# Causal masking of the transposed self-attention scores moved from a TensorE mask matmul to a GpSimd select on the exponentials, with the related constants, semaphores and schedule

A Trainium2 kernel in raw Bass, reviewed for correctness before it was run.

## The reference

~~~python
import numpy as np
import jax
import jax.numpy as jnp
def _softmax(x, axis=-1):
    return jax.nn.softmax(x, axis=axis)
def _gelu(x):
    return jax.nn.gelu(x, approximate=True)
def _silu(x):
    return jax.nn.silu(x)
def _sigmoid(x):
    return jax.nn.sigmoid(x)
def _layernorm(x, axis=-1, eps=1e-05):
    m = jnp.mean(x, axis=axis, keepdims=True)
    v = jnp.var(x, axis=axis, keepdims=True)
    return (x - m) / jnp.sqrt(v + eps)
def _scatter_add(tgt, idx, src, axis=0):
    return tgt.at[idx].add(src)
def _segment_sum(src, seg, n):
    return jax.ops.segment_sum(src, seg, n)
kernel_name = 'mk_decoder_preln_d1_seqx_r4_c7528b'
def setup_inputs(seed: int=0):
    np.random.seed(seed)
    _w = jnp.asarray
    def _rec_inputs():
        import jax
        import jax.numpy as jnp
        _rk = jax.random.key(seed)
        x = -0.0002928 + 1 * jax.random.normal(jax.random.fold_in(_rk, 1), (4, 1024, 256), jnp.float32)
        _lenS = 1024 - jax.random.randint(jax.random.fold_in(_rk, 7), (4,), 0, max(1, 1024 // 4) + 1, jnp.int32)
        _lenS2 = 77 - jax.random.randint(jax.random.fold_in(_rk, 8), (4,), 0, max(1, 77 // 4) + 1, jnp.int32)
        _ctx_1024P = jax.random.normal(jax.random.fold_in(_rk, 11), (4, 16, 256), jnp.float32)
        _ctx_1024c = jax.random.dirichlet(jax.random.fold_in(_rk, 511), 0.3 * jnp.ones((16,), jnp.float32), (4, 77))
        _ctx_1024t = jnp.einsum('bsk,bkd->bsd', _ctx_1024c, _ctx_1024P)
        _ctx_1024t = _ctx_1024t * jax.lax.rsqrt(jnp.mean(jnp.square(_ctx_1024t)) + 1e-12) * 0.953939
        ctx_1024 = -1.39393e-06 + 0.999914 * (_ctx_1024t + 0.3 * jax.random.normal(jax.random.fold_in(_rk, 611), (4, 77, 256), jnp.float32))
        _validS = jnp.arange(1024)[None, :] < _lenS[:, None]
        _validS2 = jnp.arange(77)[None, :] < _lenS2[:, None]
        _causal = jnp.tril(jnp.ones((1024, 1024), dtype=bool))
        mask_BxSxS2_bk1 = jnp.broadcast_to(_validS2[:, None, :], (4, 1024, 77))
        return (x, ctx_1024, mask_BxSxS2_bk1)
    x, ctx_1024, mask_BxSxS2_bk1 = _rec_inputs()
    def _L0_attn_setup():
        import jax, jax.numpy as jnp
        import numpy as np
        D_MODEL = 256
        N_HEADS = 16
        HEAD_DIM = D_MODEL // N_HEADS
        MAX_SHIFT = HEAD_DIM // 2
        BATCH, SEQ = (2, 512)
        def _forward(x, Wq, bq, Wk, bk, Wv, bv, Wo, bo, W_cross, shift_weights, gate):
            b, s, _ = x.shape
            H, hd = (W_cross.shape[0], W_cross.shape[1])
            ms = shift_weights.shape[1]
            Q = (x @ Wq.T + bq).reshape(b, s, H, hd)
            K = (x @ Wk.T + bk).reshape(b, s, H, hd)
            V = (x @ Wv.T + bv).reshape(b, s, H, hd)
            Qt = jnp.einsum('bqhf,hfg->bqhg', Q, W_cross)
            scores_cross = jnp.einsum('bqhd,bkhd->bhqk', Qt, K)
            f = jnp.arange(hd)[:, None]
            g = jnp.arange(hd)[None, :]
            tau = g - f
            valid = (tau >= 0) & (tau < ms)
            M = jnp.where(valid[None], shift_weights[:, jnp.clip(tau, 0, ms - 1)], 0.0)
            K_mixed = jnp.einsum('hfg,bkhg->bkhf', M, K)
            scores_conv = jnp.einsum('bqhf,bkhf->bhqk', Q, K_mixed)
            gt = jax.nn.sigmoid(gate).reshape(1, H, 1, 1)
            scale = hd ** (-0.5)
            scores = (gt * scores_cross + (1.0 - gt) * scores_conv) * scale
            causal = jnp.tril(jnp.ones((s, s), dtype=bool))
            scores = jnp.where(causal[None, None], scores, -jnp.inf)
            attn = jax.nn.softmax(scores, axis=-1)
            out = jnp.einsum('bhqk,bkhd->bqhd', attn, V).reshape(b, s, H * hd)
            return out @ Wo.T + bo
        key = jax.random.key(seed)
        ks = jax.random.split(key, 12)
        s = 0.02
        x = jax.random.normal(ks[0], (BATCH, SEQ, D_MODEL), dtype=jnp.float32)
        Wq = jax.random.normal(ks[1], (D_MODEL, D_MODEL), dtype=jnp.float32) * s
        bq = jnp.zeros((D_MODEL,), jnp.float32)
        Wk = jax.random.normal(ks[2], (D_MODEL, D_MODEL), dtype=jnp.float32) * s
        bk = jnp.zeros((D_MODEL,), jnp.float32)
        Wv = jax.random.normal(ks[3], (D_MODEL, D_MODEL), dtype=jnp.float32) * s
        bv = jnp.zeros((D_MODEL,), jnp.float32)
        Wo = jax.random.normal(ks[4], (D_MODEL, D_MODEL), dtype=jnp.float32) * s
        bo = jnp.zeros((D_MODEL,), jnp.float32)
        eye = jnp.broadcast_to(jnp.eye(HEAD_DIM, dtype=jnp.float32), (N_HEADS, HEAD_DIM, HEAD_DIM))
        W_cross = eye + 0.01 * jax.random.normal(ks[5], (N_HEADS, HEAD_DIM, HEAD_DIM), dtype=jnp.float32)
        decay = jnp.exp(-jnp.arange(MAX_SHIFT, dtype=jnp.float32) / (MAX_SHIFT / 4.0))
        shift_weights = jnp.broadcast_to(decay, (N_HEADS, MAX_SHIFT)).copy()
        gate = jnp.zeros((N_HEADS,), jnp.float32)
        return {'x': x, 'Wq': Wq, 'bq': bq, 'Wk': Wk, 'bk': bk, 'Wv': Wv, 'bv': bv, 'Wo': Wo, 'bo': bo, 'W_cross': W_cross, 'shift_weights': shift_weights, 'gate': gate}
    _L0_attn_all = _L0_attn_setup()
    _L0_attn_in = {k: v for k, v in _L0_attn_all.items() if k in ('Wq', 'bq', 'Wk', 'bk', 'Wv', 'bv', 'Wo', 'bo', 'W_cross', 'shift_weights', 'gate')}
    del _L0_attn_all
    def _L0_xattn_setup():
        import jax, jax.numpy as jnp
        import numpy as np
        EMBED_DIM = 256
        HEAD = 16
        DK = EMBED_DIM // HEAD
        B, S = (2, 512)
        NEG = -1000000000.0
        key = jax.random.key(seed)
        ks = jax.random.split(key, 8)
        d = {'query': jax.random.normal(ks[0], (B, S, EMBED_DIM), jnp.float32), 'key': jax.random.normal(ks[1], (B, S, EMBED_DIM), jnp.float32), 'value': jax.random.normal(ks[2], (B, S, EMBED_DIM), jnp.float32), 'masked': jax.random.randint(ks[3], (B, S, S), 0, 2).astype(bool), 'Wq': jax.random.normal(ks[4], (EMBED_DIM, EMBED_DIM), jnp.float32) / np.sqrt(EMBED_DIM), 'Wk': jax.random.normal(ks[5], (EMBED_DIM, EMBED_DIM), jnp.float32) / np.sqrt(EMBED_DIM), 'Wv': jax.random.normal(ks[6], (EMBED_DIM, EMBED_DIM), jnp.float32) / np.sqrt(EMBED_DIM), 'Wo': jax.random.normal(ks[7], (EMBED_DIM, EMBED_DIM), jnp.float32) / np.sqrt(EMBED_DIM)}
        return d
    _L0_xattn_all = _L0_xattn_setup()
    _L0_xattn_in = {k: v for k, v in _L0_xattn_all.items() if k in ('Wq', 'Wk', 'Wv', 'Wo')}
    del _L0_xattn_all
    def _L0_ffn_setup():
        import jax, jax.numpy as jnp
        import numpy as np
        DIM = 256
        HIDDEN = 768
        SCALE = 1.0 / 127.0
        def _dequant(w_int, dtype):
            return w_int.astype(dtype) * jnp.asarray(SCALE, dtype)
        key = jax.random.key(seed)
        k_x, k_g, k_u, k_d = jax.random.split(key, 4)
        x = jax.random.normal(k_x, (4, 512, DIM), dtype=jnp.float32)
        w_gate = jax.random.randint(k_g, (HIDDEN, DIM), -127, 128, dtype=jnp.int32)
        w_up = jax.random.randint(k_u, (HIDDEN, DIM), -127, 128, dtype=jnp.int32)
        w_down = jax.random.randint(k_d, (DIM, HIDDEN), -127, 128, dtype=jnp.int32)
        return {'x': x, 'w_gate': w_gate, 'w_up': w_up, 'w_down': w_down}
    _L0_ffn_all = _L0_ffn_setup()
    _L0_ffn_in = {k: v for k, v in _L0_ffn_all.items() if k in ('w_gate', 'w_up', 'w_down')}
    del _L0_ffn_all
    return {'x': x, 'ctx_1024': ctx_1024, 'mask_BxSxS2_bk1': mask_BxSxS2_bk1, 'L0_attn_Wq': _L0_attn_in['Wq'], 'L0_attn_bq': _L0_attn_in['bq'], 'L0_attn_Wk': _L0_attn_in['Wk'], 'L0_attn_bk': _L0_attn_in['bk'], 'L0_attn_Wv': _L0_attn_in['Wv'], 'L0_attn_bv': _L0_attn_in['bv'], 'L0_attn_Wo': _L0_attn_in['Wo'], 'L0_attn_bo': _L0_attn_in['bo'], 'L0_attn_W_cross': _L0_attn_in['W_cross'], 'L0_attn_shift_weights': _L0_attn_in['shift_weights'], 'L0_attn_gate': _L0_attn_in['gate'], 'L0_xattn_Wq': _L0_xattn_in['Wq'], 'L0_xattn_Wk': _L0_xattn_in['Wk'], 'L0_xattn_Wv': _L0_xattn_in['Wv'], 'L0_xattn_Wo': _L0_xattn_in['Wo'], 'L0_ffn_w_gate': _L0_ffn_in['w_gate'], 'L0_ffn_w_up': _L0_ffn_in['w_up'], 'L0_ffn_w_down': _L0_ffn_in['w_down']}
def reference(x, ctx_1024, mask_BxSxS2_bk1, L0_attn_Wq, L0_attn_bq, L0_attn_Wk, L0_attn_bk, L0_attn_Wv, L0_attn_bv, L0_attn_Wo, L0_attn_bo, L0_attn_W_cross, L0_attn_shift_weights, L0_attn_gate, L0_xattn_Wq, L0_xattn_Wk, L0_xattn_Wv, L0_xattn_Wo, L0_ffn_w_gate, L0_ffn_w_up, L0_ffn_w_down):
    import jax
    import jax.numpy as jnp
    def _L0_attn_ref(x, Wq, bq, Wk, bk, Wv, bv, Wo, bo, W_cross, shift_weights, gate):
        import jax, jax.numpy as jnp
        import numpy as np
        D_MODEL = 256
        N_HEADS = 16
        HEAD_DIM = D_MODEL // N_HEADS
        MAX_SHIFT = HEAD_DIM // 2
        BATCH, SEQ = (2, 512)
        def _forward(x, Wq, bq, Wk, bk, Wv, bv, Wo, bo, W_cross, shift_weights, gate):
            b, s, _ = x.shape
            H, hd = (W_cross.shape[0], W_cross.shape[1])
            ms = shift_weights.shape[1]
            Q = (x @ Wq.T + bq).reshape(b, s, H, hd)
            K = (x @ Wk.T + bk).reshape(b, s, H, hd)
            V = (x @ Wv.T + bv).reshape(b, s, H, hd)
            Qt = jnp.einsum('bqhf,hfg->bqhg', Q, W_cross)
            scores_cross = jnp.einsum('bqhd,bkhd->bhqk', Qt, K)
            f = jnp.arange(hd)[:, None]
            g = jnp.arange(hd)[None, :]
            tau = g - f
            valid = (tau >= 0) & (tau < ms)
            M = jnp.where(valid[None], shift_weights[:, jnp.clip(tau, 0, ms - 1)], 0.0)
            K_mixed = jnp.einsum('hfg,bkhg->bkhf', M, K)
            scores_conv = jnp.einsum('bqhf,bkhf->bhqk', Q, K_mixed)
            gt = jax.nn.sigmoid(gate).reshape(1, H, 1, 1)
            scale = hd ** (-0.5)
            scores = (gt * scores_cross + (1.0 - gt) * scores_conv) * scale
            causal = jnp.tril(jnp.ones((s, s), dtype=bool))
            scores = jnp.where(causal[None, None], scores, -jnp.inf)
            attn = jax.nn.softmax(scores, axis=-1)
            out = jnp.einsum('bhqk,bkhd->bqhd', attn, V).reshape(b, s, H * hd)
            return out @ Wo.T + bo
        return _forward(x, Wq, bq, Wk, bk, Wv, bv, Wo, bo, W_cross, shift_weights, gate)
    def _L0_xattn_ref(query, key, value, masked, Wq, Wk, Wv, Wo):
        import jax, jax.numpy as jnp
        import numpy as np
        EMBED_DIM = 256
        HEAD = 16
        DK = EMBED_DIM // HEAD
        B, S = (2, 512)
        NEG = -1000000000.0
        def split_heads(x):
            b, s, _ = x.shape
            return x.reshape(b, s, HEAD, DK).transpose(0, 2, 1, 3)
        q = split_heads(query @ Wq)
        k = split_heads(key @ Wk)
        v = split_heads(value @ Wv)
        scale = 1.0 / jnp.sqrt(jnp.asarray(DK, q.dtype))
        scores = jnp.einsum('bhqd,bhkd->bhqk', q, k) * scale
        scores = jnp.where(masked[:, None, :, :], NEG, scores)
        attn = jax.nn.softmax(scores, axis=-1)
        out = jnp.einsum('bhqk,bhkd->bhqd', attn, v)
        out = out.transpose(0, 2, 1, 3).reshape(query.shape[0], -1, EMBED_DIM)
        return out @ Wo
    def _L0_ffn_ref(x, w_gate, w_up, w_down):
        import jax, jax.numpy as jnp
        import numpy as np
        DIM = 256
        HIDDEN = 768
        SCALE = 1.0 / 127.0
        def _dequant(w_int, dtype):
            return w_int.astype(dtype) * jnp.asarray(SCALE, dtype)
        wg = _dequant(w_gate, x.dtype)
        wu = _dequant(w_up, x.dtype)
        wd = _dequant(w_down, x.dtype)
        gate = jnp.einsum('bsd,hd->bsh', x, wg)
        up = jnp.einsum('bsd,hd->bsh', x, wu)
        h = jax.nn.silu(gate) * up
        return jnp.einsum('bsh,dh->bsd', h, wd)
    x = x + _L0_attn_ref(_layernorm(x, axis=-1), L0_attn_Wq, L0_attn_bq, L0_attn_Wk, L0_attn_bk, L0_attn_Wv, L0_attn_bv, L0_attn_Wo, L0_attn_bo, L0_attn_W_cross, L0_attn_shift_weights, L0_attn_gate)
    x = x + _L0_xattn_ref(_layernorm(x, axis=-1), ctx_1024, ctx_1024, mask_BxSxS2_bk1, L0_xattn_Wq, L0_xattn_Wk, L0_xattn_Wv, L0_xattn_Wo)
    x = x + _L0_ffn_ref(_layernorm(x, axis=-1), L0_ffn_w_gate, L0_ffn_w_up, L0_ffn_w_down)
    return x
_drawn_inputs = setup_inputs
def setup_inputs(seed=0):
    import zlib
    import numpy as np
    out = dict(_drawn_inputs(seed))
    spreads = {'L0_attn_bq': (0.0, 0.8),
     'L0_attn_bk': (0.0, 0.8),
     'L0_attn_bv': (0.0, 0.1),
     'L0_attn_bo': (0.0, 0.1),
     'L0_attn_gate': (0.0, 0.8)}
    factors = {'L0_attn_Wq': 8.0,
     'L0_attn_Wk': 8.0,
     'L0_attn_Wv': 4.687,
     'L0_attn_W_cross': 8.0,
     'L0_attn_shift_weights': 8.0}
    for name, (base, spread) in spreads.items():
        noise = np.random.default_rng([zlib.crc32(name.encode()), seed]).standard_normal(out[name].shape)
        drawn = base * np.exp(spread * noise) if base else spread * noise
        out[name] = jnp.asarray(drawn.astype(out[name].dtype))
    for name, factor in factors.items():
        out[name] = (out[name] * factor).astype(out[name].dtype)
    return out
~~~

## The kernel before

This version passed the check below.

Parts that the change does not touch are left out, as marked.

~~~python
from contextlib import ExitStack
import concourse.bass as bass
from concourse import mybir
F32 = mybir.dt.float32
F32R = mybir.dt.float32r
BF16 = mybir.dt.bfloat16
I32 = mybir.dt.int32
U8 = mybir.dt.uint8
ALU = mybir.AluOpType
ACT = mybir.ActivationFunctionType
AX = mybir.AxisListType.X
P = 128
NEG = -1.0e30
EPS = 1e-5
HG = 4
SLOTS = 6
Q_RUNS = ((0, 0, 3), (3, 0, 2), (5, 0, 1))
K_RUNS = ((0, 0, 3), (3, 1, 2), (5, 2, 1))
def need(eng, semaphore, count):
    if count > 0:
        eng.wait_ge(semaphore, count)
def program(nc, x, ctx_t, mask_t, Wq, bq, Wk_t, bk, Wv_t, bv, Wo_t, bo, W_cross, shift_w, gate,
            xWq, xWk, xWv, xWo, gate_t, up_t, down_t, out):
    B, S, D = x.shape
    S2 = ctx_t.shape[2]
    H, HD = W_cross.shape[0], W_cross.shape[1]
    MS = shift_w.shape[1]
    HID = gate_t.shape[1]
    KT = D // P
    HT = HID // P
    CH = 512
    J = CH // P
    G = B * H // HG
    GB = H // HG
    HP = P // HD
    SK = 80
    R = SLOTS * HD
    RM = R + 2
    MR = 96
    VW = 2 * HD
    VC = HD + 1
    NKT = S // P
    NB = 3
    SCALE = float(HD) ** -0.5
    WSCALE = 1.0 / 127.0
    NCH = B * S // CH
    DT = S * H // P
    assert (D, HD, S, S2 <= SK, HG * VW, NCH) == (256, 16, 1024, True, P, 2 * B)
    def dram(name, shape, dt):
        return nc.dram_tensor(name, shape, dt, kind="Internal").ap()
# ... lines 51 to 58 left out
    ov = out.rearrange("b (h j p) d -> (b h) p j d", j=J, p=P)
    root = ExitStack()
    with root:
        side = ["left"]
        def sb(scope, name, shape, dt=F32):
            return scope.enter_context(nc.sbuf_tensor(name, shape, dt, side=side[0]))
        def sem(name):
            return root.enter_context(nc.semaphore(name))
        def sems(name, n):
            return [sem(f"{name}{i}") for i in range(n)]
        bank = [root.enter_context(nc.psum_tensor(f"bank{i}", [P, 512], F32)) for i in range(8)]
        s_phase = sem("s_phase")
        def arrive(eng):
            eng.drain().then_inc(s_phase, 1)
        def barrier(eng, n):
            arrive(eng)
            eng.wait_ge(s_phase, 5 * n)
        ident = sb(root, "ident", [P, P])
        identb = sb(root, "identb", [P, P], BF16)
        tri_q = sb(root, "tri_q", [P, HG, P], BF16)
        tri_k = sb(root, "tri_k", [P, HG, P], BF16)
        negid = sb(root, "negid", [MR, HG, SK], BF16)
        sel = sb(root, "sel", [3 * H, KT, P], BF16)
        mhalf = sb(root, "mhalf", [P, J])
        ones = sb(root, "ones", [P, 512], BF16)
        minus = sb(root, "minus", [2, 512], BF16)
        xres = sb(root, "xres", [P, NCH, J, D])
        wo = sb(root, "wo", [P, KT, D])
        xwq = sb(root, "xwq", [P, KT, D])
        xwo = sb(root, "xwo", [P, KT, D])
        bo_b = sb(root, "bo_b", [P, D])
        vx = sb(root, "vx", [SK, B, H, VW])
        NSUM = J + 7
        def moments(v, s_sum, c, src, stat, mom, ve, sign=1.0):
            for j in range(J):
                nc.vector.bn_stats(stat[:, j], src[:, j]).then_inc(s_sum, 1)
# ... lines 95 to 104 left out
            nc.vector.tensor_tensor(ve, mom[:, 4], mom[:, 5], ALU.add).then_inc(s_sum, 1)
        def cut_products(dst, terms):
            n = 0
            for a, b in terms:
                for i, j in ((0, 0), (0, 1), (1, 0)):
                    mm = nc.tensor.matmul(dst, a[:, i], b[:, j], start=(n == 0), stop=(n == 3 * len(terms) - 1))
                    n += 1
            return mm
        s_xb = sem("s_xb")
        qkv = root.enter_context(ExitStack())
        wq = sb(qkv, "wq", [P, 2, KT, D], F32R)
        wk = sb(qkv, "wk", [P, 2, KT, D], F32R)
        wv = sb(qkv, "wv", [P, 2, KT, D], F32R)
        qkb = sb(qkv, "qkb", [P, 2, KT])
        bv_b = sb(qkv, "bv_b", [P, D])
        n_q = sb(qkv, "n_q", [P, KT, D])
        n_k = sb(qkv, "n_k", [P, KT, D])
        n_v = sb(qkv, "n_v", [P, KT, D])
        bq_c = sb(qkv, "bq_c", [P, KT])
        wc = sb(qkv, "wc", [P, KT, HD])
        sw = sb(qkv, "sw", [P, KT, MS])
        gt = sb(qkv, "gt", [P, KT])
        ge = sb(qkv, "ge", [P, KT])
        gs = sb(qkv, "gs", [P, 2, KT])
        blk = sb(qkv, "blk", [P, P])
        tau = sb(qkv, "tau", [P, MS, P])
        mix = sb(qkv, "mix", [P, KT, P])
        ablk = sb(qkv, "ablk", [P, KT, P])
        trif = sb(qkv, "trif", [P, 2, P])
        self_ = sb(qkv, "self_", [3 * H, KT, P])
        stat = sb(qkv, "a_stat", [P, 2, J, 6])
        mom = sb(qkv, "a_mom", [P, 2, 6, J])
        ve = sb(qkv, "a_ve", [P, 2, J])
        rstd = sb(qkv, "a_rstd", [P, 2, J])
        xn = sb(qkv, "a_xn", [P, 2, J, D])
        xnt = sb(qkv, "a_xnt", [P, 2, 2, KT, CH], F32R)
        parts = sb(qkv, "a_parts", [P, 2, 4, 3, CH], BF16)
        rest = sb(qkv, "a_rest", [P, 4, CH])
        vst = sb(qkv, "a_vst", [P, 2, GB, J, VC, HG])
        xwk = sb(qkv, "xwk", [P, KT, D])
        xwv = sb(qkv, "xwv", [P, KT, D])
        ctx = sb(qkv, "ctx", [P, KT, B * S2])
        kp = sb(qkv, "kp", [P, KT, 3, B, SK], BF16)
        kr = sb(qkv, "kr", [P, KT, B, S2])
# ... lines 149 to 155 left out
        s_g = sem("a_g")
        s_con = sem("a_con")
        s_a = sem("a_a")
        s_v = sem("a_v")
# ... lines 160 to 185 left out
        TB, QKB, VB = (0, 1), (2, 3, 4, 5), (6, 7)
        FOLD, CTXK, CTXV = (2, 3, 4), (5, 6), (7, 5)
        N_SMALL = 2 + 2 * KT
        def part_at(n, part):
            return part if n < KT else 2 - part
        def qkv_sync(sp):
# ... lines 192 to 209 left out
            for dst, src in ((wo, Wo_t), (xwq, xWq), (xwo, xWo)):
                sp.dma_start(dst[:], src.rearrange("(t p) n -> p t n", p=P)).then_inc(s_later, 16)
            sp.dma_start(bo_b[:], bo.rearrange("(a n) -> a n", a=1).to_broadcast([P, D])).then_inc(s_later, 16)
            def chunk(c):
# ... lines 214 to 226 left out
                if c in (3, 4):
                    for w in range(2):
                        sp.wait_ge(so[w], 64)
                        sp.wait_ge(vo[w], 16)
                    sp.wait_ge(s_set, c - 2)
                    load_self(sp, c - 3)
            for c in range(NCH):
# ... lines 234 to 239 left out
        def qkv_gpsimd(g):
# ... lines 241 to 244 left out
            g.wait_ge(s_g, 4)
            nc.gpsimd.affine_select(out=blk[:], in_=blk[:], compare_op=ALU.is_ge, fill=0.0,
                                    base=0, pattern=[[-HD, HP], [0, HD]], channel_multiplier=1).then_inc(s_g, 1)
            nc.gpsimd.affine_select(out=tau[:], in_=tau[:], compare_op=ALU.not_equal, fill=1.0,
                                    base=0, pattern=[[-1, MS], [1, P]], channel_multiplier=-1).then_inc(s_g, 1)
            nc.gpsimd.affine_select(out=ident[:], in_=ident[:], compare_op=ALU.not_equal, fill=1.0,
                                    base=0, pattern=[[-1, P]], channel_multiplier=1).then_inc(s_g, 1)
            g.wait_ge(s_g, 7)
            nc.gpsimd.affine_select(out=blk[:], in_=blk[:], compare_op=ALU.is_ge, fill=0.0,
                                    base=HD - 1, pattern=[[HD, HP], [0, HD]], channel_multiplier=-1).then_inc(s_g, 1)
            g.wait_ge(s_g, 8)
            def weight_low(raw, w, which):
                g.wait_ge(s_wh, which + 1)
                nc.gpsimd.tensor_tensor(w[:, 1], raw[:], w[:, 0].bitcast(F32), ALU.subtract).then_inc(s_kl, 1)
            nc.gpsimd.memset(trif[:], 0.0).then_inc(s_con, 1)
            nc.gpsimd.memset(self_[:], 0.0).then_inc(s_con, 1)
            nc.gpsimd.memset(vx[:], 0.0).then_inc(s_con, 1)
            nc.gpsimd.memset(kp[:], 0.0).then_inc(s_con, 1)
            g.wait_ge(s_con, 4)
            nc.gpsimd.memset(vx[0:S2, :, :, HD:VW], 1.0).then_inc(s_con, 1)
            nc.gpsimd.affine_select(out=trif[:, 0, :], in_=trif[:, 0, :], compare_op=ALU.is_ge, fill=NEG,
                                    base=0, pattern=[[-1, P]], channel_multiplier=1).then_inc(s_con, 1)
            nc.gpsimd.affine_select(out=trif[:, 1, :], in_=trif[:, 1, :], compare_op=ALU.is_ge, fill=NEG,
                                    base=0, pattern=[[1, P]], channel_multiplier=-1).then_inc(s_con, 1)
            for part in range(3):
                nc.gpsimd.affine_select(out=self_[:], in_=self_[:], compare_op=ALU.not_equal, fill=1.0,
                                        base=-H * part, pattern=[[-HP, KT], [-1, HP], [0, HD]],
                                        channel_multiplier=1).then_inc(s_con, 1)
                g.wait_ge(s_con, 8 + part)
            power1(g, 0)
            weight_low(n_k, wk, 0)
            weight_low(n_v, wv, 1)
            for h in range(HG):
                nc.gpsimd.tensor_copy(tri_q[:, h, :], trif[:, 0, :]).then_inc(s_con, 1)
                nc.gpsimd.tensor_copy(tri_k[:, h, :], trif[:, 1, :]).then_inc(s_con, 1)
                nc.gpsimd.tensor_scalar(negid[:, h, :], ident[0:MR, 0:SK], NEG, None, ALU.mult).then_inc(s_con, 1)
            nc.gpsimd.tensor_copy(identb[:], ident[:]).then_inc(s_con, 1)
            nc.gpsimd.tensor_copy(sel[:], self_[:]).then_inc(s_con, 1)
            g.wait_ge(s_con, 10 + 3 * HG + 2)
            g.wait_ge(s_kl, 2)
            def low(c, n):
                g.wait_ge(s_m, 4 * c + n + 1)
                nc.gpsimd.tensor_tensor(parts[:, c % 2, n, part_at(n, 2)], rest[:, n], parts[:, c % 2, n, part_at(n, 1)],
                                        ALU.subtract).then_inc(s_lo, 1)
            self_constants(g, 0, 2)
            power1(g, 1)
            for c in range(NCH):
                low(c, 0)
                low(c, 1)
                if c + 2 < NCH:
                    power1(g, c + 2)
                low(c, 2)
                low(c, 3)
            g.wait_ge(s_lo, 4 * NCH)
# ... lines 299 to 396 left out
        def qkv_scalar(a):
# ... lines 398 to 419 left out
            turned(0)
            a.wait_ge(s_con, 5)
            for o in range(KT):
                a.wait_ge(s_cx, 1 + o + 1)
# ... lines 424 to 431 left out
            def high(c, n):
                a.wait_ge(s_qk, 4 * c + n + 1)
                nc.scalar.activation(parts[:, c % 2, n, part_at(n, 0)], bank[QKB[n]][:], ACT.Identity,
                                     bias=qkb[:, n // KT, n % KT:n % KT + 1]).then_inc(s_hi, 1)
            def middle(c, n):
                a.wait_ge(s_r, 4 * c + n + 1)
# ... lines 438 to 451 left out
        def qkv_tensor(t):
# ... lines 453 to 500 left out
            for c in range(NCH):
                t.wait_ge(s_xt, KT * (c + 1))
                for n in range(4):
# ... lines 504 to 511 left out
                    m.then_inc(s_qk, 1)
                    if n == 1 and c + 1 < NCH:
                        turn(c + 1)
                values(c, 0)
# ... lines 516 to 518 left out
        def self_plan():
            mx_units, st_units, sets = [], [], []
            for half in range(2):
                for r in range(4):
                    if half:
                        mx_units += [(half, 1, r, h, 1, 0, 512, False) for h in range(HG)]
                    hb = HG // (r + 1)
                    mx_units += [(half, 2 * half, r, h, hb, half * 512, (r + 1) * P, True)
                                 for h in range(0, HG, hb)]
            for half in range(2):
                for kt in range(4 * half + 4):
                    diag = kt >= 4 * half
                    q0 = (kt % 4) * P if diag else 0
                    n = 512 - q0
                    hb = max(1, (512 // n) // 2 * 2)
                    first = len(st_units)
                    st_units += [(half, kt, h, hb, q0, n, diag) for h in range(0, HG, hb)]
                    sets.append((half, kt, first, len(st_units), kt == 0, kt == 4 * half + 3, q0, n, hb))
            return mx_units, st_units, sets
        mx_units, st_units, sets = self_plan()
        NST = len(st_units)
        n_half = sum(1 for m in mx_units if m[0] == 0)
        half_end = [max(s[3] for s in sets if s[0] == h) for h in range(2)]
        joint_end = [sets[s - s % 2 + 1][3] for s in range(len(sets))]
        ring = [("m", i) for i in range(len(mx_units))]
        ring.insert(n_half + 4, ("t", 0))
        ring.append(("t", 1))
        NMX = len(ring)
        NPS, LAG, LATE = 16, 3, 3
        MXB, STB, PVB = (0, 1, 2), (3, 4, 5), (6, 7)
        NMB, NSB = len(MXB), len(STB)
        plan, at = [], 0
        for u in range(NST):
            plan.append(("s", u, 0))
            plan += [("p", s, -1) for s in range(len(sets)) if joint_end[s] - 1 == NST + u - LAG]
            plan += [("p", s, 0) for s in range(len(sets)) if joint_end[s] - 1 == u - LAG]
            if u == LATE:
                plan.append(("r", NMX - 1, 0))
            upto = max(0, u - LATE + 1) * (NMX - 1) // (NST - LATE)
            plan += [("r", n, 1) for n in range(at, upto)]
            at = upto
        side[0] = "right"
        stq, stk, va = [], [], []
        def place_self(scope, n):
            for i in range(len(stq), len(stq) + n):
                stq.append(sb(scope, f"stq{i}", [P, 2, HG, 512], BF16))
                stk.append(sb(scope, f"stk{i}", [P, HG, S], BF16))
                va.append(sb(scope, f"va{i}", [P, NKT, VC, HG]))
        self_right = root.enter_context(ExitStack())
        pm = sb(self_right, "pm", [P, 3, HG, 4])
        mxv = sb(self_right, "mxv", [P, HG * 4])
        mt = sb(self_right, "mt", [P, 2, 2, HG * 4], BF16)
        mrow = sb(self_right, "mrow", [2 * HG * 4, 2, 2, P], BF16)
        place_self(self_right, 2)
        side[0] = "left"
        ld = sems("b_ld", NB)
        NLD = 2 * len(Q_RUNS) + len(K_RUNS) + 1
        s_set = sem("b_set")
        s_pad = sem("b_pad")
        s_mxf = sem("b_mxf")
        s_mxe = sem("b_mxe")
        s_cmb = sem("b_cmb")
        s_mt = sem("b_mt")
        md = [sems(f"b_md{i}", 2) for i in range(2)]
        s_st = sem("b_st")
        s_ex = sem("b_ex")
        s_pv = sem("b_pv")
        s_u = sem("b_u")
        us = sems("b_us", 2)
        NOUT = 16 * 2 * HG
        def self_constants(g, i0, i1):
            for i in range(i0, i1):
                nc.gpsimd.memset(stk[i][R:RM], -1.0).then_inc(s_set, 1)
            g.wait_ge(s_set, i1)
        def load_self(eng, g):
            b, i, n = g // GB, g % GB, g % NB
            heads = slice(HG * (i % 2), HG * (i % 2 + 1))
            for slot, first, number in Q_RUNS:
                for c in range(2):
                    eng.dma_start(stq[n][HD * slot:HD * (slot + number), c],
                                  qk3[0, b, i // 2, first:first + number, :, c * 512:(c + 1) * 512]
                                  .rearrange("c (r h) s -> (c r) h s", h=HP)[:, heads]).then_inc(ld[n], 16)
            for slot, first, number in K_RUNS:
                eng.dma_start(stk[n][HD * slot:HD * (slot + number)],
                              qk3[1, b, i // 2, first:first + number]
                              .rearrange("c (r h) s -> (c r) h s", h=HP)[:, heads]).then_inc(ld[n], 16)
            eng.dma_start(va[n][:].rearrange("p n d h -> p n (d h)"), vs[g]).then_inc(ld[n], 16)
        def self_sync(sp):
            def maxima(g, c):
                sp.wait_ge(s_mxe, g * NMX + ring.index(("t", c)) + 1)
                for t in range(2):
                    sp.dma_start(stq[g % NB][R + t:R + t + 1, c].rearrange("a h q -> a (h q)"),
                                 mrow[16 * t:16 * (t + 1), g % 2, c]).then_inc(md[g % 2][c], 16)
            def store(g):
# ... lines 613 to 623 left out
            for g in range(G):
                maxima(g, 1)
                if g:
                    store(g - 1)
                    if g + NB - 1 < G:
                        sp.wait_ge(s_pv, g * NST)
                        load_self(sp, g + NB - 1)
                if g + 1 < G:
                    maxima(g + 1, 0)
                b = g // GB - 1
                if b >= 0 and g % GB == 2:
                    store_shares(sp, b)
                if b >= 0 and g % GB == 3:
                    load_shares(sp, b)
            store(G - 1)
        def self_gpsimd(g):
            self_constants(g, 2, NB)
            nc.gpsimd.memset(ones[:], 1.0).then_inc(s_pad, 1)
            g.wait_ge(s_pad, 1)
            nc.gpsimd.memset(minus[:], -1.0).then_inc(s_pad, 1)
            g.wait_ge(s_pad, 2)
            g.wait_ge(s_later, 16 * 4)
            for c in range(NCH):
                nc.gpsimd.tensor_tensor(xres[:, c], xres[:, c], bo_b[:, None, :].to_broadcast([P, J, D]),
                                        ALU.add).then_inc(s_xb, 1)
            power2(g, 0)
            power2(g, 1)
        def self_vector(v, first):
            def item(g, n):
                kind, m = ring[n]
                N = g * NMX + n
                src = bank[MXB[N % NMB]]
                v.wait_ge(s_mxf, N + 1)
                if kind == "t":
                    nc.vector.tensor_copy(mrow[:, g % 2, m], src[0:32, 0:P // 2].bitcast(BF16)).then_inc(s_mxe, 1)
                    return
                half, k, r, h0, hb, _, w, _ = mx_units[m]
                nc.vector.tensor_reduce(pm[:, k, h0:h0 + hb, r],
                                        src[:, 0:hb * w].rearrange("p (h w) -> p h w", h=hb),
                                        AX, ALU.max).then_inc(s_mxe, 1)
                if m == n_half - 1 or m == len(mx_units) - 1:
                    parts_of_max(g, half, N)
            def parts_of_max(g, c, N):
# ... lines 667 to 672 left out
                nc.vector.tensor_copy(mt[:, c, 0], m).then_inc(s_cmb, 1)
                v.wait_ge(s_cmb, 3 * g + (3 if c else 1))
                nc.vector.tensor_tensor(mt[:, c, 1], m, mt[:, c, 0], ALU.subtract).then_inc(s_mt, 1)
            if first:
                for n in range(NMX - 1):
                    item(0, n)
                return
            for g in range(G):
                item(g, NMX - 1)
                if g + 1 < G:
                    for n in range(NMX - 1):
                        item(g + 1, n)
                b = g // GB - 1
                if b >= 0 and g % GB == 1:
                    shares(v, b)
            mid_early_vector(v)
        def self_scalar(a):
            def outputs(g, c):
                if c == 0:
                    need(a, us[g % 2], NOUT * (g // 2))
                a.wait_ge(s_pv, g * NST + half_end[c])
                nc.scalar.activation(u_out[:, g % 2, c * 512:(c + 1) * 512], bank[PVB[c]][:],
                                     ACT.Identity).then_inc(s_u, 1)
            for i in range(2, NB):
                a.wait_ge(s_set, i + 1)
                load_self(a, i)
            for g in range(G):
                for u, (half, kt, h0, hb, q0, n, diag) in enumerate(st_units):
                    U = g * NST + u
                    a.wait_ge(s_st, U + 1)
                    need(a, s_pv, U + 1 - NPS)
                    nc.scalar.activation(prob[:, U % NPS, 0:hb * n], bank[STB[U % NSB]][:, 0:hb * n],
                                         ACT.Exp).then_inc(s_ex, 1)
                    if u == half_end[0] + LAG + 2:
                        outputs(g, 0)
                    if g and u == LAG + 2:
                        outputs(g - 1, 1)
            outputs(G - 1, 1)
        def self_tensor(t, first):
            def maxima(g, n):
                i, N = g % NB, g * NMX + n
                kind, m = ring[n]
                dst = bank[MXB[N % NMB]]
                if n == 0:
                    t.wait_ge(ld[i], 16 * NLD * (g // NB + 1))
                need(t, s_mxe, N + 1 - NMB)
                if kind == "t":
                    t.wait_ge(s_mt, 2 * g + m + 1)
                    nc.tensor.transpose(dst[0:32, 0:P // 2].bitcast(BF16),
                                        mt[:, m].rearrange("p t m -> p (t m)"), identb[:]).then_inc(s_mxf, 1)
                    return
                half, k, r, h0, hb, k0, w, diag = mx_units[m]
                for h in range(hb):
                    mm = nc.tensor.matmul(dst[:, h * w:(h + 1) * w],
                                          stq[i][0:R, half, h0 + h, r * P:(r + 1) * P],
                                          stk[i][0:R, h0 + h, k0:k0 + w],
                                          start=(h == 0), stop=not diag, skip_group_check=True)
                if diag:
                    mm = nc.tensor.matmul(dst[:, 0:hb * w].rearrange("p (h w) -> p h w", h=hb)[:, :, w - P:w],
                                          identb[:], tri_q[:, 0:hb], start=False, stop=True, skip_group_check=True)
                mm.then_inc(s_mxf, 1)
            def scores(g, u):
                i, U = g % NB, g * NST + u
                half, kt, h0, hb, q0, n, diag = st_units[u]
                if u == 0 or u == half_end[0]:
                    t.wait_ge(md[g % 2][half], 32 * (g // 2 + 1))
                need(t, s_ex, U + 1 - NSB)
                dst = bank[STB[U % NSB]]
                for h in range(hb):
                    mm = nc.tensor.matmul(dst[:, h * n:(h + 1) * n],
                                          stk[i][0:RM, h0 + h, kt * P:(kt + 1) * P], stq[i][0:RM, half, h0 + h, q0:q0 + n],
                                          start=(h == 0), stop=not diag, skip_group_check=True)
                if diag:
                    mm = nc.tensor.matmul(dst[:, 0:hb * n].rearrange("p (h n) -> p h n", h=hb)[:, :, 0:P],
                                          identb[:], tri_k[:, 0:hb], start=False, stop=True, skip_group_check=True)
                mm.then_inc(s_st, 1)
            def products(g, s):
                half, kt, first, end, fresh, last, q0, n, hb = sets[s]
                if fresh:
                    need(t, s_u, 2 * g + half - 1)
                t.wait_ge(s_ex, g * NST + end)
                for h in range(HG):
                    mm = nc.tensor.matmul(bank[PVB[half]][h * VW:h * VW + VC, q0:512], va[g % NB][:, kt, :, h],
                                          prob[:, (g * NST + first + h // hb) % NPS, (h % hb) * n:(h % hb + 1) * n],
                                          start=fresh, stop=last)
                mm.then_inc(s_pv, end - first)
            if first:
                for n in range(NMX - 1):
                    maxima(0, n)
                return
            t.wait_ge(s_r, 4 * NCH)
            t.wait_ge(s_ve, 2 * NCH)
            t.wait_ge(s_set, NB)
            for g in range(G):
                for what, which, ahead in plan:
                    if g == G - 1 and what == "s" and which in EARLY:
                        if which == min(EARLY):
                            t.wait_ge(s_mxe, G * NMX)
                        EARLY[which](t)
                    if what == "s":
                        scores(g, which)
                    elif what == "p" and g + ahead >= 0:
                        products(g + ahead, which)
                    elif what == "r" and g + ahead < G:
                        maxima(g + ahead, which)
            for s in range(len(sets)):
                if joint_end[s] - 1 > NST - 1 - LAG:
                    products(G - 1, s)
        s_rd = sem("c_rd")
# ... lines 782 to 799 left out
        OB, QB, BB, EB = (0, 1), (4, 5), (6, 7), 2
        TB2 = (2, 3)
        N_EARLY = 3
# ... lines 803 to 808 left out
        def shares(v, b):
# ... lines 810 to 814 left out
            for part in range(2):
                v.wait_ge(s_rd, n + 2 * part + 1)
                nc.vector.tensor_copy(r3[:, q, part], den[:, b]).then_inc(s_rd, 1)
                v.wait_ge(s_rd, n + 2 * part + 2)
                if part == 0:
                    nc.vector.tensor_tensor(den[:, b], den[:, b], r3[:, q, 0], ALU.subtract).then_inc(s_rd, 1)
                else:
                    nc.vector.tensor_tensor(r3[:, q, 2], den[:, b], r3[:, q, 1], ALU.subtract).then_inc(s_rd, 1)
        def spread(t, c, k):
# ... lines 824 to 827 left out
            nc.tensor.matmul(bank[EB if c < N_EARLY else BB[k]][:], sel[:, k], rd[:, b, u * CH:(u + 1) * CH],
                             start=True, stop=True).then_inc(s_bc, 1)
        def quotients(v, c, k):
            b, u = c // 2, c % 2
            v.wait_ge(s_bc, KT * c + k + 1)
            o = oall[:, b, k, u * CH:(u + 1) * CH]
            nc.vector.tensor_tensor(o, bank[EB if c < N_EARLY else BB[k]][:], o, ALU.mult).then_inc(s_on, 1)
        def project2(t, c):
            t.wait_ge(s_on, KT * (c + 1))
            for w in range(2):
                need(t, s_x1, 2 * (c - 1) + w + 1)
                for i in range(2):
                    for k in range(KT):
                        mm = nc.tensor.matmul(bank[OB[w]][:, i * D:(i + 1) * D],
                                              oall[:, c // 2, k, (c % 2) * CH + (2 * w + i) * P:(c % 2) * CH + (2 * w + i + 1) * P], wo[:, k],
                                              start=(k == 0), stop=(k == KT - 1))
                mm.then_inc(s_pj, 1)
        def sums2(v, c):
            u = c % 3
# ... lines 847 to 853 left out
            moments(v, cs_sum, c, xres[:, c], cstat[:, u], cmom[:, u], cve[:, u], -1.0)
        def power2(g, c):
            u = c % 3
            g.wait_ge(cs_sum, NSUM * (c + 1))
# ... lines 858 to 872 left out
        EARLY = self_early
# ... lines 874 to 928 left out
        def mid_scalar(a):
            def normalise(c):
                a.wait_ge(cs_nm, c + 1)
                need(a, cs_tr, KT * (c - 1))
                for j in range(J):
                    nc.scalar.activation(cxn[:, c % 2, j], xres[:, c, j], ACT.Identity,
                                         scale=crstd[:, c % 3, j:j + 1],
                                         bias=cneg[:, c % 3, j:j + 1]).then_inc(cs_xn, 1)
            def turned(c):
                need(a, cs_q, KT * (c - 1))
# ... lines 939 to 960 left out
        def mid_tensor(t):
            def turn(c):
                t.wait_ge(cs_xn, J * (c + 1))
                for k in range(KT):
                    need(t, cs_xt, KT * (c - 1) + k + 1)
                    for j in range(J):
                        mm = nc.tensor.transpose(bank[TB2[k]][:, j * P:(j + 1) * P],
                                                 cxn[:, c % 2, j, k * P:(k + 1) * P], ident[:])
                    mm.then_inc(cs_tr, 1)
            t.wait_ge(s_u, 2 * G)
            t.wait_ge(s_on, KT * N_EARLY)
# ... lines 972 to 975 left out
            for c in range(NCH):
                t.wait_ge(cs_xt, KT * (c + 1))
                for n in range(KT):
                    need(t, cs_r, KT * (c - 1) + n + 1)
                    for k in range(KT):
                        mm = nc.tensor.matmul(bank[QB[n]][:], xwq[:, k, n * P:(n + 1) * P], cxnt[:, c % 2, k],
                                              start=(k == 0), stop=(k == KT - 1))
                    mm.then_inc(cs_q, 1)
                if c + 4 < NCH:
                    for k in range(KT):
# ... lines 986 to 1022 left out
        NPC, PW = 4, KT * HID // 4
        s_ff = sem("d_ff")
        s_fl = sem("d_fl")
        def load_later(sp):
            sp.wait_ge(s_u, 2 * G)
            for slot, first, number in K_RUNS:
                for o in range(KT):
                    sp.dma_start(xstk[HD * slot:HD * (slot + number), o * HP:(o + 1) * HP]
                                 .rearrange("p h b s -> p h (b s)"),
                                 xk3[o, first:first + number].rearrange("c (r h) s -> (c r) h s", h=HP)).then_inc(s_kx, 16)
            sp.dma_start(mku[0:S2], mask_t).then_inc(s_mu, 16)
            sp.wait_ge(s_pad, 2)
# ... lines 1035 to 1062 left out
        def load_cross(sp, g):
            b, i = g // GB, g % GB
            for slot, first, number in Q_RUNS:
                for c in range(2):
                    sp.dma_start(xstq[i][HD * slot:HD * (slot + number), c],
                                 xq3[b, i // 2, first:first + number, :, c * 512:(c + 1) * 512]
                                 .rearrange("c (r h) s -> (c r) h s", h=HP)
                                 [:, HG * (i % 2):HG * (i % 2 + 1)]).then_inc(xld[i], 16)
        def cross_sync(sp, first):
            def maxima(g, c):
                sp.wait_ge(xs_mxe, g * NMX2 + ring2.index(("t", c)) + 1)
                for t in range(2):
                    sp.dma_start(xstq[g % GB][R + t:R + t + 1, c].rearrange("a h q -> a (h q)"),
# ... lines 1076 to 1114 left out
        def cross_vector(v, first):
            def item(g, n):
                kind, m = ring2[n]
                N = g * NMX2 + n
# ... lines 1119 to 1147 left out
        def cross_scalar(a):
# ... lines 1149 to 1154 left out
            for g in range(G):
                for u in range(NST2):
                    U = g * NST2 + u
# ... lines 1158 to 1166 left out
            outputs(G - 1, 1)
        def cross_tensor(t, first):
            def maxima(g, n):
                i, b, N = g % GB, g // GB, g * NMX2 + n
                kind, m = ring2[n]
                dst = bank[MXB[N % NMB]]
                if n == 0:
                    t.wait_ge(xld[i], 32 * len(Q_RUNS) * (b + 1))
                need(t, xs_mxe, N + 1 - NMB)
                if kind == "t":
                    t.wait_ge(xs_mt, 2 * g + m + 1)
                    nc.tensor.transpose(dst[0:32, 0:P // 2].bitcast(BF16),
                                        xmt[:, m].rearrange("p t m -> p (t m)"), identb[:]).then_inc(xs_mxf, 1)
                    return
                for h in range(HG):
                    nc.tensor.matmul(dst[:, h * SK:(h + 1) * SK], xstq[i][0:R, m // 4, h, m % 4 * P:(m % 4 + 1) * P],
                                     xstk[0:R, i * HG + h, b], start=(h == 0), stop=False, skip_group_check=True)
                nc.tensor.matmul(dst[:, 0:HG * SK], mk[:, b, m * P:(m + 1) * P], negid[:].rearrange("k h l -> k (h l)"),
                                 start=False, stop=True, skip_group_check=True).then_inc(xs_mxf, 1)
            def scores(g, u):
                i, b, U = g % GB, g // GB, g * NST2 + u
# ... lines 1188 to 1197 left out
                nc.tensor.matmul(dst[0:cols, :], negid[:].rearrange("k h l -> k (h l)")[:, 0:cols], mk[:, b, q],
                                 start=False, stop=True, skip_group_check=True).then_inc(xs_st, 1)
            def products(g, half):
                i, b = g % GB, g // GB
                need(t, xs_u, 2 * g + half - 1)
                t.wait_ge(xs_ex, g * NST2 + HG * (half + 1))
                for h in range(HG):
                    mm = nc.tensor.matmul(bank[PVB[half]][h * VW:(h + 1) * VW, :], vx[:, b, i * HG + h],
                                          xprob[:, (g * NST2 + half * HG + h) % NPS2], start=True, stop=True)
                mm.then_inc(xs_pv, HG)
            if first:
                t.wait_ge(s_kx, 16 * KT * len(K_RUNS))
                t.wait_ge(s_mk, 1)
                t.wait_ge(xs_set, 32)
# ... lines 1212 to 1289 left out
        def project3(t, c):
            t.wait_ge(es_on, c + 1)
            for w in range(2):
                need(t, es_yo, 2 * (c - 2) + w + 1)
                for i in range(2):
                    for k in range(KT):
                        mm = nc.tensor.matmul(bank[OB[w]][:, i * D:(i + 1) * D],
                                              oin2[:, c % 2, k, (2 * w + i) * P:(2 * w + i + 1) * P], xwo[:, k],
                                              start=(k == 0), stop=(k == KT - 1))
                mm.then_inc(es_op, 1)
        def ffn_sync(sp):
            for w in range(2):
# ... lines 1302 to 1393 left out
        def ffn_tensor(t):
            def turn(c):
                t.wait_ge(es_xn, J * (c + 1))
                for k in range(KT):
                    need(t, es_xt, KT * (c - 1) + k + 1)
                    for j in range(J):
                        mm = nc.tensor.transpose(bank[TB2[k]][:, j * P:(j + 1) * P],
                                                 exn[:, c % 2, j, k * P:(k + 1) * P], ident[:])
                    mm.then_inc(es_tr, 1)
            def gate_up(c, h):
                if h == 0:
                    t.wait_ge(es_xt, KT * (c + 1))
                need(t, es_h, HT * c + h - 1)
                for w_, o in ((wg, 4), (wu, 5)):
                    mm = cut_products(bank[o + 2 * (h % 2)][:],
                                      [(w_[:, :, k, h * P:(h + 1) * P], exnt[:, c % 2, :, k]) for k in range(KT)])
                mm.then_inc(es_gu, 1)
            def down(c):
                t.wait_ge(es_hl, HT * (c + 1))
                if c + 1 < NCH:
                    t.wait_ge(es_x2, 2 * (c + 1) + 2)
                for w in range(2):
                    for i in range(2):
                        tok = slice((2 * w + i) * P, (2 * w + i + 1) * P)
                        mm = cut_products(bank[OB[w]][:, i * D:(i + 1) * D],
                                          [(ht[:, c % 2, :, h, tok], wd[:, :, h]) for h in range(HT)])
                    mm.then_inc(es_y, 1)
            t.wait_ge(s_fl, 3 * NPC)
            turn(0)
# ... lines 1423 to 1595 left out
def kernel(**inputs):
# ... lines 1597 to 1629 left out
    for name, a in laid:
        a = np.ascontiguousarray(a)
        arrays[name] = a
        args.append(nc.dram_tensor(name, a.shape, mybir.dt.from_np(a.dtype), kind="ExternalInput").ap())
    out = nc.dram_tensor("out", given["x"].shape, F32, kind="ExternalOutput").ap()
# ... lines 1635 to 1638 left out
~~~

## The change

The transposed score units on the causal diagonal no longer receive a TensorE matmul that adds `tri_k`. ScalarE exponentiates the raw diagonal block, and GpSimd then zeroes the entries whose key is later than the query, using `affine_select` in place on `prob` and signalling `s_cov`. The value products wait on `s_cov` for diagonal sets, and `LAG` grows by one to hide the extra hop. The residual bias adds and the first two `power2` calls are spread among the covers, and the `s_set` waits move to where TensorE first reads the constant rows.

~~~diff
--- before.py
+++ after.py
@@ -75,9 +75,8 @@
             eng.wait_ge(s_phase, 5 * n)
         ident = sb(root, "ident", [P, P])
         identb = sb(root, "identb", [P, P], BF16)
         tri_q = sb(root, "tri_q", [P, HG, P], BF16)
-        tri_k = sb(root, "tri_k", [P, HG, P], BF16)
         negid = sb(root, "negid", [MR, HG, SK], BF16)
         sel = sb(root, "sel", [3 * H, KT, P], BF16)
         mhalf = sb(root, "mhalf", [P, J])
         ones = sb(root, "ones", [P, 512], BF16)
@@ -129,9 +128,9 @@
         blk = sb(qkv, "blk", [P, P])
         tau = sb(qkv, "tau", [P, MS, P])
         mix = sb(qkv, "mix", [P, KT, P])
         ablk = sb(qkv, "ablk", [P, KT, P])
-        trif = sb(qkv, "trif", [P, 2, P])
+        trif = sb(qkv, "trif", [P, P])
         self_ = sb(qkv, "self_", [3 * H, KT, P])
         stat = sb(qkv, "a_stat", [P, 2, J, 6])
         mom = sb(qkv, "a_mom", [P, 2, 6, J])
         ve = sb(qkv, "a_ve", [P, 2, J])
@@ -261,27 +260,24 @@
             nc.gpsimd.memset(vx[:], 0.0).then_inc(s_con, 1)
             nc.gpsimd.memset(kp[:], 0.0).then_inc(s_con, 1)
             g.wait_ge(s_con, 4)
             nc.gpsimd.memset(vx[0:S2, :, :, HD:VW], 1.0).then_inc(s_con, 1)
-            nc.gpsimd.affine_select(out=trif[:, 0, :], in_=trif[:, 0, :], compare_op=ALU.is_ge, fill=NEG,
+            nc.gpsimd.affine_select(out=trif[:], in_=trif[:], compare_op=ALU.is_ge, fill=NEG,
                                     base=0, pattern=[[-1, P]], channel_multiplier=1).then_inc(s_con, 1)
-            nc.gpsimd.affine_select(out=trif[:, 1, :], in_=trif[:, 1, :], compare_op=ALU.is_ge, fill=NEG,
-                                    base=0, pattern=[[1, P]], channel_multiplier=-1).then_inc(s_con, 1)
             for part in range(3):
                 nc.gpsimd.affine_select(out=self_[:], in_=self_[:], compare_op=ALU.not_equal, fill=1.0,
                                         base=-H * part, pattern=[[-HP, KT], [-1, HP], [0, HD]],
                                         channel_multiplier=1).then_inc(s_con, 1)
-                g.wait_ge(s_con, 8 + part)
+                g.wait_ge(s_con, 7 + part)
             power1(g, 0)
             weight_low(n_k, wk, 0)
             weight_low(n_v, wv, 1)
             for h in range(HG):
-                nc.gpsimd.tensor_copy(tri_q[:, h, :], trif[:, 0, :]).then_inc(s_con, 1)
-                nc.gpsimd.tensor_copy(tri_k[:, h, :], trif[:, 1, :]).then_inc(s_con, 1)
+                nc.gpsimd.tensor_copy(tri_q[:, h, :], trif[:]).then_inc(s_con, 1)
                 nc.gpsimd.tensor_scalar(negid[:, h, :], ident[0:MR, 0:SK], NEG, None, ALU.mult).then_inc(s_con, 1)
             nc.gpsimd.tensor_copy(identb[:], ident[:]).then_inc(s_con, 1)
             nc.gpsimd.tensor_copy(sel[:], self_[:]).then_inc(s_con, 1)
-            g.wait_ge(s_con, 10 + 3 * HG + 2)
+            g.wait_ge(s_con, 9 + 2 * HG + 2)
             g.wait_ge(s_kl, 2)
             def low(c, n):
                 g.wait_ge(s_m, 4 * c + n + 1)
                 nc.gpsimd.tensor_tensor(parts[:, c % 2, n, part_at(n, 2)], rest[:, n], parts[:, c % 2, n, part_at(n, 1)],
@@ -538,14 +534,15 @@
         mx_units, st_units, sets = self_plan()
         NST = len(st_units)
         n_half = sum(1 for m in mx_units if m[0] == 0)
         half_end = [max(s[3] for s in sets if s[0] == h) for h in range(2)]
+        diagonal = [u for u in range(NST) if st_units[u][6]]
         joint_end = [sets[s - s % 2 + 1][3] for s in range(len(sets))]
         ring = [("m", i) for i in range(len(mx_units))]
         ring.insert(n_half + 4, ("t", 0))
         ring.append(("t", 1))
         NMX = len(ring)
-        NPS, LAG, LATE = 16, 3, 3
+        NPS, LAG, LATE = 16, 4, 3
         MXB, STB, PVB = (0, 1, 2), (3, 4, 5), (6, 7)
         NMB, NSB = len(MXB), len(STB)
         plan, at = [], 0
         for u in range(NST):
@@ -581,8 +578,9 @@
         s_mt = sem("b_mt")
         md = [sems(f"b_md{i}", 2) for i in range(2)]
         s_st = sem("b_st")
         s_ex = sem("b_ex")
+        s_cov = sem("b_cov")
         s_pv = sem("b_pv")
         s_u = sem("b_u")
         us = sems("b_us", 2)
         NOUT = 16 * 2 * HG
@@ -642,13 +640,29 @@
             g.wait_ge(s_pad, 1)
             nc.gpsimd.memset(minus[:], -1.0).then_inc(s_pad, 1)
             g.wait_ge(s_pad, 2)
             g.wait_ge(s_later, 16 * 4)
-            for c in range(NCH):
+            def cover(i, u):
+                half, kt, h0, hb, q0, n, diag = st_units[u]
+                U = i * NST + u
+                g.wait_ge(s_ex, U + 1)
+                block_ = prob[:, U % NPS, 0:hb * n].rearrange("p (h n) -> p h n", h=hb)[:, :, 0:P]
+                nc.gpsimd.affine_select(out=block_, in_=block_, compare_op=ALU.is_ge, fill=0.0,
+                                        base=0, pattern=[[0, hb], [1, P]], channel_multiplier=-1).then_inc(s_cov, 1)
+            def bias(c):
                 nc.gpsimd.tensor_tensor(xres[:, c], xres[:, c], bo_b[:, None, :].to_broadcast([P, J, D]),
                                         ALU.add).then_inc(s_xb, 1)
-            power2(g, 0)
-            power2(g, 1)
+            for i in range(G):
+                for u in diagonal[:len(diagonal) // 2]:
+                    cover(i, u)
+                if 1 <= i <= NCH:
+                    bias(i - 1)
+                if i == G - 1:
+                    power2(g, 0)
+                for n, u in enumerate(diagonal[len(diagonal) // 2:]):
+                    if i == G - 1 and n == 2 * HG:
+                        power2(g, 1)
+                    cover(i, u)
         def self_vector(v, first):
             def item(g, n):
                 kind, m = ring[n]
                 N = g * NMX + n
@@ -693,9 +707,8 @@
                 a.wait_ge(s_pv, g * NST + half_end[c])
                 nc.scalar.activation(u_out[:, g % 2, c * 512:(c + 1) * 512], bank[PVB[c]][:],
                                      ACT.Identity).then_inc(s_u, 1)
             for i in range(2, NB):
-                a.wait_ge(s_set, i + 1)
                 load_self(a, i)
             for g in range(G):
                 for u, (half, kt, h0, hb, q0, n, diag) in enumerate(st_units):
                     U = g * NST + u
@@ -733,25 +746,27 @@
                 mm.then_inc(s_mxf, 1)
             def scores(g, u):
                 i, U = g % NB, g * NST + u
                 half, kt, h0, hb, q0, n, diag = st_units[u]
+                if g < NB and u == 0:
+                    t.wait_ge(s_set, g + 1)
                 if u == 0 or u == half_end[0]:
                     t.wait_ge(md[g % 2][half], 32 * (g // 2 + 1))
                 need(t, s_ex, U + 1 - NSB)
                 dst = bank[STB[U % NSB]]
                 for h in range(hb):
                     mm = nc.tensor.matmul(dst[:, h * n:(h + 1) * n],
                                           stk[i][0:RM, h0 + h, kt * P:(kt + 1) * P], stq[i][0:RM, half, h0 + h, q0:q0 + n],
-                                          start=(h == 0), stop=not diag, skip_group_check=True)
-                if diag:
-                    mm = nc.tensor.matmul(dst[:, 0:hb * n].rearrange("p (h n) -> p h n", h=hb)[:, :, 0:P],
-                                          identb[:], tri_k[:, 0:hb], start=False, stop=True, skip_group_check=True)
+                                          start=(h == 0), stop=True, skip_group_check=True)
                 mm.then_inc(s_st, 1)
             def products(g, s):
                 half, kt, first, end, fresh, last, q0, n, hb = sets[s]
                 if fresh:
                     need(t, s_u, 2 * g + half - 1)
-                t.wait_ge(s_ex, g * NST + end)
+                if first in diagonal:
+                    t.wait_ge(s_cov, g * len(diagonal) + diagonal.index(end - 1) + 1)
+                else:
+                    t.wait_ge(s_ex, g * NST + end)
                 for h in range(HG):
                     mm = nc.tensor.matmul(bank[PVB[half]][h * VW:h * VW + VC, q0:512], va[g % NB][:, kt, :, h],
                                           prob[:, (g * NST + first + h // hb) % NPS, (h % hb) * n:(h % hb + 1) * n],
                                           start=fresh, stop=last)
@@ -761,9 +776,8 @@
                     maxima(0, n)
                 return
             t.wait_ge(s_r, 4 * NCH)
             t.wait_ge(s_ve, 2 * NCH)
-            t.wait_ge(s_set, NB)
             for g in range(G):
                 for what, which, ahead in plan:
                     if g == G - 1 and what == "s" and which in EARLY:
                         if which == min(EARLY):
~~~

## The check

The check is the build for the chip, then a run in the instruction-level simulator with its race detector on. The run must end, and the outputs must be finite and agree with the reference within bounds. The ways it can end:

A. it passes
B. a data race: two accesses to the same memory (SBUF, PSUM or DRAM) that nothing orders, a PSUM bank conflict among them
C. a semaphore race: a wait that different increments can meet, or an increment or clear that is not ordered with a wait and can change what the wait sees
D. deadlock or hang: instructions wait on each other for ever, whether the build finds the cycle, the simulator stops, or the run times out
E. NaN or inf turns up in an output or on the way
F. wrong values: finite, but they differ from the reference by more than the check allows
G. a read of memory that was never written or still holds another tile's data, or an access out of bounds
H. the build refuses the kernel: no space, an operand or instruction that the hardware rules do not allow, or a check of the builder such as low-precision accumulation
I. the chip stops the program with an error

## The review, before the run

**Range of the exponential (highest risk).** `scores` subtracts the row maximum through rows `R:RM`, where `stk` holds -1 and `stq` holds the two parts of the maximum. That maximum is still causal, because `maxima` still adds `tri_q`. The diagonal scores are now unmasked when `ACT.Exp` runs, so a future key may lie far above the maximum.

- Wq and Wk have deviation 0.16, so over 256 normalised inputs Q and K have deviation about 2.56, or about 2.7 with the biases.
- The mixing matrix has diagonal near 8 and Frobenius norm near 34. A score therefore has deviation about 0.25 · 7.2 · 34 ≈ 61.
- For query 0 the maximum is the single score (0,0). The best of the 127 future keys in its block is typically about 150 above zero.
- fp32 and bf16 exponentials overflow above about 88.7. Over 64 batch-heads and many early queries, inf in `prob` is practically certain.
- The old path added -1e30 first and gave exact zeros.
- `affine_select(... fill=0.0)` should replace each inf before the products, so the final numbers may be right. The inf is nevertheless written by ScalarE and read by GpSimd.

**Select geometry.** Partition is key and free index is query. `[[0, hb], [1, P]]` with multiplier -1 keeps q - k >= 0. The first 128 columns of each head slice are the diagonal block. Safe.

**`s_cov` counts.** The unit list has 38 entries. Diagonal units are 0–10 and 27–37, so there are 22 per group. GpSimd covers them in that order, and `g * len(diagonal) + diagonal.index(end - 1) + 1` matches. The cover waits on `s_ex`, so the exponential's writes are ordered before the products.

**`prob` reuse.** With 16 slots, the exponential of U waits for `s_pv >= U - 15`. Those products already waited for the covers, so no exponential overtakes a cover. At LAG 4 the product pairs are issued at u = 11, 14, 22, 30, then 0 and 3 of the next group. U = 37 needs 22 and has 27; next-group u = 6 needs 29 and has 38. No cycle. The tail condition picks up both last pairs of group 15.

**`power2` between covers.** At i = 15 GpSimd blocks on `cs_sum` after cover 10. The first product needing cover 27 or later is pair (s8, s9). That pair falls after the whole plan of the last group, so every `EARLY` projection is issued first. `power2(g, 1)` sits before covers 35–37, which are also needed only in the tail. No deadlock found.

**`s_con`.** The count runs 4, 5, 6, then 7, 8, 9 for the parts, then 8 copies and 2 more, giving 19 = `9 + 2 * HG + 2`. The ScalarE wait for 5 still names the `vx` ones.

**`s_set`.** The memset rows 96–97 are disjoint from the loaded rows 0–95, and TensorE now waits `g + 1` before its first read of the constant rows of each set. ScalarE's dropped wait matters only if it also ordered the load of set 2 after the qkv phase. The phase barrier should do that, but its call is in omitted lines.

**PSUM.** Each head slice now has `stop=True`, and only h = 0 has `start=True`. The Trainium skill (PSUM — Partial Sum Buffer) says the first matmul clears the whole bank's bits and later ones overwrite where the bit is clear. The slices are disjoint and `skip_group_check=True` is set.

**Bias.** `bias(0..7)` runs in groups 1–8, before the early projections of group 15. The `s_xb` total is still 8.

**Output banks.** `outputs(g, 0)` moves to u = 17 and `outputs(g-1, 1)` to u = 6, both after their products. The `s_u` waits still match.

The place that deserves the least trust is `ACT.Exp` on unmasked diagonal scores against a causal maximum. What remains open is whether an inf that is removed one instruction later is tolerated.

A 0.37, B 0.05, C 0.01, D 0.03, E 0.49, F 0.02, G 0.01, H 0.02, I 0.00

Forecast: E

## The result

The version produced NaN or inf.

~~~text
NonfiniteError: dt.float32@bank3_set:[[512, 128], [1, 512]]_acted has 160 nonfinite elements, 0.244140625%
~~~

## Why

**The fault.** The change takes the causal mask out of the scores and applies it after the exponential. The removed lines are the `if diag:` matmul in `scores` that added `tri_k` (0 or -1e30) to each diagonal block. `self_scalar` still runs `nc.scalar.activation(prob[:, U % NPS, 0:hb * n], bank[STB[U % NSB]][:, 0:hb * n], ACT.Exp)`. It now runs on future keys too.

The subtracted maximum was left causal. In `self_tensor`, `maxima` still adds `tri_q`, and rows `R:RM` of `stq` and `stk` subtract that result. For an allowed key the exponent is therefore about zero or below. For a future key nothing bounds it.

**The arithmetic.** The weight factors and bias spreads in `setup_inputs` give Q and K a deviation near 2.7. The mixing matrix has a Frobenius norm near 34, so a score deviates by about 0.25 · 7.2 · 34 ≈ 61. Query 0 has a one-key maximum and 127 unmasked future keys in its block, the best of them typically near 150. fp32 `exp` overflows above about 88.7, so early queries produce inf.

**The message.** It names a float32 quantity of bank 3, 128 by 512, tagged `_acted`. That reads as the result of an activation on bank 3. 160 of 65536 elements is the printed 0.244140625%.

`STB` is (3, 4, 5), so unit U = 0 uses bank 3. Unit 0 is half 0, `kt` 0, with `hb` = 1 and `n` = 512, a diagonal unit with 8128 future entries. It is the first exponential of the self-attention scores, and it fits the shape. U = 3, U = 9 and later diagonal units on bank 3 also fit, and the message does not name the trip.

The order of events is: TensorE writes raw scores, ScalarE exponentiates them and the check fires. `cover` would zero the entries only after `g.wait_ge(s_ex, U + 1)`, which is too late for this check.

**Repair.** No repair is shown. The smallest supported one (not run) masks before `ACT.Exp` again:
- restore `tri_k`, the `[P, 2, P]` form of `trif`, its second `affine_select` and the copy into `tri_k`;
- restore the `s_con` counts `8 + part` and `10 + 3 * HG + 2`;
- restore `stop=not diag` and the mask matmul.

It should remove this overflow, because future exponents become about -1e30 and `exp` gives 0, as in the version that passed. The covers and `s_cov` would then be redundant and could go, with `products` waiting on `s_ex` again. The new `LAG`, the moved `s_set` waits and the spread-out `bias` and `power2` calls have nothing to do with the message.

Taking the maximum over future keys as well would remove the overflow but is no safe substitute. A future key 150 above an early query's allowed keys would underflow all of that query's allowed terms.

**Not settled.** The evidence does not say whether the 160 values are all inf, or whether the final output would have matched had the run continued.

## On a chip

Probably only the checker objects, since `affine_select` with `fill=0.0` is written to replace exactly the future entries before `products` reads `prob`, so an inf there should not reach a sum. This rests on the code alone; nothing shown settles what ScalarE's `exp` returns for a large finite input or how the select treats an inf on the chip.

## The review in hindsight

The review was right. The deciding step was to put numbers on the unmasked exponent: "A score therefore has deviation about 0.25 · 7.2 · 34 ≈ 61", set against a maximum that is "still causal, because `maxima` still adds `tri_q`" and against the overflow limit of 88.7. It then placed the inf at the ScalarE write and not in the output: "The inf is nevertheless written by ScalarE and read by GpSimd". That is where the message stands.

It left open "whether an inf that is removed one instruction later is tolerated" and so kept 0.37 on a pass. The check's own list answers much of it: way E covers NaN or inf "in an output or on the way", and an inf written by ScalarE is on the way even if it is overwritten later. That wording supported more weight on E and less on a pass.

## What to carry to other kernels

When a mask moves from before an exponential to after it, recompute the range of every masked entry against the maximum that is still subtracted. A maximum taken over allowed entries bounds only those entries. Use the real input scales to see whether the rest pass about 88.7 in fp32. A later select to zero does not help with a check that looks at the activation's result.
